# A change to a kernel

A Trainium2 kernel in Tile for eight cores. Each change is traced through the code before it is run; then its result is given, and at the end why.

## The reference

~~~python
import numpy as np
import jax
import jax.numpy as jnp
def _softmax(x, axis=-1):
    return jax.nn.softmax(x, axis=axis)
def _gelu(x):
    return jax.nn.gelu(x, approximate=True)
def _silu(x):
    return jax.nn.silu(x)
def _sigmoid(x):
    return jax.nn.sigmoid(x)
def _layernorm(x, axis=-1, eps=1e-05):
    m = jnp.mean(x, axis=axis, keepdims=True)
    v = jnp.var(x, axis=axis, keepdims=True)
    return (x - m) / jnp.sqrt(v + eps)
def _scatter_add(tgt, idx, src, axis=0):
    return tgt.at[idx].add(src)
def _segment_sum(src, seg, n):
    return jax.ops.segment_sum(src, seg, n)
kernel_name = 'mk_xattn_ffn_d1_seqx_r4_e16a37'
def setup_float32(seed: int=0):
    np.random.seed(seed)
    _w = jnp.asarray
    def _rec_inputs():
        import jax
        import jax.numpy as jnp
        _rk = jax.random.key(0)
        x = -0.0002928 + 1 * jax.random.normal(jax.random.fold_in(_rk, 1), (128, 128, 256), jnp.float32)
        _lenS = 128 - jax.random.randint(jax.random.fold_in(_rk, 7), (128,), 0, max(1, 128 // 4) + 1, jnp.int32)
        _lenS2 = 128 - jax.random.randint(jax.random.fold_in(_rk, 8), (128,), 0, max(1, 128 // 4) + 1, jnp.int32)
        _ctx_1024P = jax.random.normal(jax.random.fold_in(_rk, 11), (128, 16, 256), jnp.float32)
        _ctx_1024c = jax.random.dirichlet(jax.random.fold_in(_rk, 511), 0.3 * jnp.ones((16,), jnp.float32), (128, 128))
        _ctx_1024t = jnp.einsum('bsk,bkd->bsd', _ctx_1024c, _ctx_1024P)
        _ctx_1024t = _ctx_1024t * jax.lax.rsqrt(jnp.mean(jnp.square(_ctx_1024t)) + 1e-12) * 0.953939
        ctx_1024 = -1.39393e-06 + 0.999914 * (_ctx_1024t + 0.3 * jax.random.normal(jax.random.fold_in(_rk, 611), (128, 128, 256), jnp.float32))
        return (x, ctx_1024)
    x, ctx_1024 = _rec_inputs()
    def _L0_xattn_setup():
        import jax, jax.numpy as jnp
        import numpy as np
        B, T, D, H = (2, 512, 256, 16)
        DH = D // H
        key = jax.random.key(0)
        ks = jax.random.split(key, 11)
        s = 1.0 / np.sqrt(D)
        return {'q': jax.random.normal(ks[0], (B, T, D), jnp.float32), 'k': jax.random.normal(ks[1], (B, T, D), jnp.float32), 'v': jax.random.normal(ks[2], (B, T, D), jnp.float32), 'wq_w': jax.random.normal(ks[3], (D, D), jnp.float32) * s, 'wq_b': jnp.zeros((D,), jnp.float32), 'wk_w': jax.random.normal(ks[4], (D, D), jnp.float32) * s, 'wk_b': jnp.zeros((D,), jnp.float32), 'wv_w': jax.random.normal(ks[5], (D, D), jnp.float32) * s, 'wv_b': jnp.zeros((D,), jnp.float32), 'wo_w': jax.random.normal(ks[6], (D, D), jnp.float32) * s, 'wo_b': jnp.zeros((D,), jnp.float32)}
    _L0_xattn_all = _L0_xattn_setup()
    _L0_xattn_in = {k: v for k, v in _L0_xattn_all.items() if k in ('wq_w', 'wq_b', 'wk_w', 'wk_b', 'wv_w', 'wv_b', 'wo_w', 'wo_b')}
    del _L0_xattn_all
    def _L0_ffn_setup():
        import jax, jax.numpy as jnp
        import numpy as np
        B, T, D, E, H = (8, 512, 256, 8, 64)
        LN_EPS = 1e-05
        key = jax.random.key(0)
        ks = jax.random.split(key, 4)
        return {'x': jax.random.normal(ks[0], (B, T, D), dtype=jnp.float32), 'Wg': jax.random.normal(ks[1], (E, D), dtype=jnp.float32) * 0.02, 'ln_scale': jnp.ones((E, D), dtype=jnp.float32), 'ln_bias': jnp.zeros((E, D), dtype=jnp.float32), 'W1': jax.random.normal(ks[2], (E, D, H), dtype=jnp.float32) * 0.02, 'b1': jnp.zeros((E, H), dtype=jnp.float32), 'W2': jax.random.normal(ks[3], (E, H, D), dtype=jnp.float32) * 0.02, 'b2': jnp.zeros((E, D), dtype=jnp.float32)}
    _L0_ffn_all = _L0_ffn_setup()
    _L0_ffn_in = {k: v for k, v in _L0_ffn_all.items() if k in ('Wg', 'ln_scale', 'ln_bias', 'W1', 'b1', 'W2', 'b2')}
    del _L0_ffn_all
    return {'x': x, 'ctx_1024': ctx_1024, 'L0_xattn_wq_w': _L0_xattn_in['wq_w'], 'L0_xattn_wq_b': _L0_xattn_in['wq_b'], 'L0_xattn_wk_w': _L0_xattn_in['wk_w'], 'L0_xattn_wk_b': _L0_xattn_in['wk_b'], 'L0_xattn_wv_w': _L0_xattn_in['wv_w'], 'L0_xattn_wv_b': _L0_xattn_in['wv_b'], 'L0_xattn_wo_w': _L0_xattn_in['wo_w'], 'L0_xattn_wo_b': _L0_xattn_in['wo_b'], 'L0_ffn_Wg': _L0_ffn_in['Wg'], 'L0_ffn_ln_scale': _L0_ffn_in['ln_scale'], 'L0_ffn_ln_bias': _L0_ffn_in['ln_bias'], 'L0_ffn_W1': _L0_ffn_in['W1'], 'L0_ffn_b1': _L0_ffn_in['b1'], 'L0_ffn_W2': _L0_ffn_in['W2'], 'L0_ffn_b2': _L0_ffn_in['b2']}
def reference_float32(x, ctx_1024, L0_xattn_wq_w, L0_xattn_wq_b, L0_xattn_wk_w, L0_xattn_wk_b, L0_xattn_wv_w, L0_xattn_wv_b, L0_xattn_wo_w, L0_xattn_wo_b, L0_ffn_Wg, L0_ffn_ln_scale, L0_ffn_ln_bias, L0_ffn_W1, L0_ffn_b1, L0_ffn_W2, L0_ffn_b2):
    import jax
    import jax.numpy as jnp
    def _L0_xattn_ref(q, k, v, wq_w, wq_b, wk_w, wk_b, wv_w, wv_b, wo_w, wo_b):
        import jax, jax.numpy as jnp
        import numpy as np
        B, T, D, H = (2, 512, 256, 16)
        DH = D // H
        b, t, d = q.shape
        wq = (q @ wq_w.T + wq_b).reshape(b, t, H, DH)
        wk = (k @ wk_w.T + wk_b).reshape(b, t, H, DH)
        wv = (v @ wv_w.T + wv_b).reshape(b, t, H, DH)
        scores = jnp.einsum('bthd,bshd->bhts', wq, wk) / jnp.sqrt(jnp.float32(DH))
        probs = jax.nn.softmax(scores, axis=-1)
        attn = jnp.einsum('bhts,bshd->bthd', probs, wv)
        attn = attn.reshape(b, t, d)
        return attn @ wo_w.T + wo_b
    def _L0_ffn_ref(x, Wg, ln_scale, ln_bias, W1, b1, W2, b2):
        import jax, jax.numpy as jnp
        import numpy as np
        B, T, D, E, H = (8, 512, 256, 8, 64)
        LN_EPS = 1e-05
        Bs, Ts, Ds = x.shape
        xt = x.reshape(Bs * Ts, Ds)
        logits = xt @ Wg.T
        top1 = jnp.argmax(logits, axis=-1)
        mu = jnp.mean(xt, axis=-1, keepdims=True)
        var = jnp.mean(jnp.square(xt - mu), axis=-1, keepdims=True)
        xhat = (xt - mu) * jax.lax.rsqrt(var + LN_EPS)
        n_experts = Wg.shape[0]
        def body(y, p):
            s_e, b_e, w1, bb1, w2, bb2, eid = p
            h = jax.nn.gelu((xhat * s_e + b_e) @ w1 + bb1, approximate=False)
            out = h @ w2 + bb2
            mask = (top1 == eid)[:, None].astype(out.dtype)
            return (y + mask * out, None)
        y0 = jnp.zeros_like(xt)
        y, _ = jax.lax.scan(body, y0, (ln_scale, ln_bias, W1, b1, W2, b2, jnp.arange(n_experts)))
        return y.reshape(Bs, Ts, Ds)
    x = x + _L0_xattn_ref(_layernorm(x, axis=-1), ctx_1024, ctx_1024, L0_xattn_wq_w, L0_xattn_wq_b, L0_xattn_wk_w, L0_xattn_wk_b, L0_xattn_wv_w, L0_xattn_wv_b, L0_xattn_wo_w, L0_xattn_wo_b)
    x = x + _L0_ffn_ref(_layernorm(x, axis=-1), L0_ffn_Wg, L0_ffn_ln_scale, L0_ffn_ln_bias, L0_ffn_W1, L0_ffn_b1, L0_ffn_W2, L0_ffn_b2)
    return x
_drawn_inputs = setup_float32
def setup_float32(seed=0):
    import zlib
    import numpy as np
    out = dict(_drawn_inputs(seed))
    spreads = {'L0_xattn_wq_b': (0.0, 0.327),
     'L0_xattn_wk_b': (0.0, 2.0),
     'L0_xattn_wv_b': (0.0, 0.1),
     'L0_xattn_wo_b': (0.0, 0.1),
     'L0_ffn_ln_scale': (1.0, 0.6),
     'L0_ffn_ln_bias': (0.0, 2.0),
     'L0_ffn_b1': (0.0, 0.8),
     'L0_ffn_b2': (0.0, 0.1)}
    factors = {}
    for name, (base, spread) in spreads.items():
        noise = np.random.default_rng([zlib.crc32(name.encode()), seed]).standard_normal(out[name].shape)
        drawn = base * np.exp(spread * noise) if base else spread * noise
        out[name] = jnp.asarray(drawn.astype(out[name].dtype))
    for name, factor in factors.items():
        out[name] = (out[name] * factor).astype(out[name].dtype)
    return out
def setup_inputs():
    return {k: jnp.asarray(v).astype(jnp.bfloat16) for k, v in setup_float32(0).items()}
def reference(**inputs):
    out = reference_float32(**{k: v.astype(jnp.float32) for k, v in inputs.items()})
    return jax.tree.map(lambda v: v.astype(jnp.bfloat16), out)
~~~

## The kernel

This version passes the check below.

~~~python
from concourse import mybir
from concourse.bass import MemoryType
from concourse.libnrt import PhysicalAddress, get_dma_mask_from_physical, logical_to_physical_core_id
BF = mybir.dt.bfloat16
F32 = mybir.dt.float32
EN = mybir.EngineType
ALU = mybir.AluOpType
ACTF = mybir.ActivationFunctionType
AX = mybir.AxisListType
C8 = ("core_a", "core_b", "hbm")
EPS = 1e-5
BIG = 1e30
PRE = "L0_xattn_"
FF = "L0_ffn_"
def input_shard_spec():
    return {"x": (C8, None, None), "ctx_1024": (C8, None, None)}
def kernel(tc, ins, outs):
    nc = tc.nc
    out = outs[0]
    x_d, c_d = ins["x"], ins["ctx_1024"]
    V, S, T, G = nc.vector, nc.scalar, nc.tensor, nc.gpsimd
    NG, GB = 4, 4
    NB = NG * GB
    from contextlib import ExitStack
    with ExitStack() as es:
        cp = es.enter_context(tc.sbuf_pool(name="const", bufs=1))
        wp = es.enter_context(tc.sbuf_pool(name="work", bufs=2))
        ps = es.enter_context(tc.tile_pool(name="psS", bufs=1, space=MemoryType.PSUM))
        po_p = es.enter_context(tc.tile_pool(name="psO", bufs=1, space=MemoryType.PSUM))
        pm = es.enter_context(tc.tile_pool(name="psM", bufs=3, space=MemoryType.PSUM))
        def mm_tile(shape, dt=F32):
            return pm.tile(shape, dt, tag="M", name="pm")
        xg, cg = [None] * NG, [None] * NG
        def load(g):
            cg[g] = cp.tile([128, GB, 256], BF, name=f"c{g}")
            xg[g] = cp.tile([128, GB, 256], BF, name=f"x{g}")
            nc.sync.dma_start(out=xg[g][:], in_=x_d[GB * g : GB * g + GB].rearrange("b t d -> t b d"))
            nc.sync.dma_start(out=cg[g][:], in_=c_d[GB * g : GB * g + GB].rearrange("b t d -> t b d"))
        load(0)
        wnat = {}
        for nme in ("wk", "wq", "wv", "wo"):
            w = cp.tile([128, 2, 256], BF, name=nme + "_n")
            nc.scalar.dma_start(out=w[:], in_=ins[f"{PRE}{nme}_w"].rearrange("(k p) d -> p k d", p=128))
            wnat[nme] = w
        w1n = cp.tile([128, 2, 8, 64], BF, name="w1n")
        w2n = cp.tile([128, 4, 256], BF, name="w2n")
        sA = cp.tile([128, 256], BF, name="sA")
        sB = cp.tile([128, 256], BF, name="sB")
        b2p = cp.tile([128, 256], BF, name="b2p")
        G.memset(sA[:], 0.0)
        G.memset(sB[:], 0.0)
        G.memset(b2p[:], 0.0)
        bqc = cp.tile([128, 2], BF, name="bqc")
        bvc = cp.tile([128, 2], BF, name="bvc")
        bor = cp.tile([1, 256], BF, name="bor")
        b1r = cp.tile([1, 512], BF, name="b1r")
        nc.scalar.dma_start(out=bqc[:], in_=ins[PRE + "wq_b"].rearrange("(k p) -> p k", p=128))
        load(1)
        load(2)
        load(3)
        nc.sync.dma_start(out=bvc[:], in_=ins[PRE + "wv_b"].rearrange("(k p) -> p k", p=128))
        nc.sync.dma_start(out=bor[:], in_=ins[PRE + "wo_b"].rearrange("(o d) -> o d", o=1))
        for k in range(2):
            nc.sync.dma_start(out=w1n[:, k], in_=ins[FF + "W1"][:, 128 * k : 128 * k + 128, :].rearrange("e p h -> p e h"))
        nc.sync.dma_start(out=w2n[:], in_=ins[FF + "W2"].rearrange("e h d -> (e h) d").rearrange("(k p) d -> p k d", p=128))
        for j in range(4):
            nc.sync.dma_start(out=sA[32 * j : 32 * j + 8, :], in_=ins[FF + "ln_bias"][:, :])
        nc.sync.dma_start(out=sB[0:8, :], in_=ins[FF + "ln_scale"][:, :])
        nc.sync.dma_start(out=sB[32:40, :], in_=ins[FF + "Wg"][:, :])
        nc.sync.dma_start(out=b2p[0:8, :], in_=ins[FF + "b2"][:, :])
        nc.sync.dma_start(out=b1r[:], in_=ins[FF + "b1"].rearrange("(o e) h -> o (e h)", o=1))
        ident = cp.tile([128, 128], BF, name="ident")
        G.memset(ident[:], 0.0)
        G.affine_select(out=ident[:], in_=ident[:], pattern=[[-1, 128]], compare_op=ALU.not_equal,
                        fill=1.0, base=0, channel_multiplier=1)
        mhalf = cp.tile([128, GB], F32, name="mhalf")
        G.memset(mhalf[:], -0.5)
        bot = cp.tile([128, 1], F32, name="bot")
        for j in range(4):
            G.memset(bot[32 * j : 32 * j + 32, :], 1.0)
            G.memset(bot[32 * j : 32 * j + 16, :], 0.0)
        desc = cp.tile([128, GB, 8], F32, name="desc")
        G.iota(desc[:], pattern=[[0, GB], [-1, 8]], base=8, channel_multiplier=0,
               allow_small_or_imprecise_dtypes=True)
        onesr = cp.tile([1, 128], BF, name="onesr")
        G.memset(onesr[:], 1.0)
        selr = cp.tile([1, 128], BF, name="selr")
        G.memset(selr[:], 0.0)
        G.memset(selr[:].rearrange("o (j e) -> o j e", j=4)[:, :, 0:8], 1.0)
        mskw = cp.tile([128, 512], F32, name="mskw")
        G.memset(mskw[:], 0.0)
        for j in range(4):
            sl = mskw[32 * j : 32 * j + 32, :].rearrange("p (e h) -> p e h", e=8)
            G.affine_select(out=sl, in_=sl, pattern=[[-1, 8], [0, 64]], compare_op=ALU.not_equal,
                            fill=BIG, base=-8, channel_multiplier=1)
        va = [cp.tile([128, GB, 16, 17], BF, name=f"va{i}") for i in range(2)]
        for t in va:
            G.memset(t[:, :, :, 16:17], 1.0)
        ohx = [cp.tile([128, GB, 4, 32], BF, name=f"ohx{i}") for i in range(2)]
        for t in ohx:
            G.memset(t[:], 0.0)
        def wT(nme, eng):
            pt = mm_tile([128, 2, 256], BF)
            for m in range(2):
                for k in range(2):
                    T.transpose(pt[:, m, k * 128 : (k + 1) * 128], wnat[nme][:, k, m * 128 : (m + 1) * 128], ident[:])
            w = cp.tile([128, 2, 256], BF, name=nme + "T")
            (S.copy if eng is S else V.tensor_copy)(out=w[:], in_=pt[:])
            return w
        def trans(src, dst, k, eng):
            pt = mm_tile([128, 2, 512], BF)
            for kk in range(2):
                for b in range(GB):
                    T.transpose(pt[:, kk, b * 128 : (b + 1) * 128], src[:, b, kk * 128 : (kk + 1) * 128], ident[:])
                if kk == 0:
                    yield
            (S.copy if eng is S else V.tensor_copy)(out=dst[:], in_=pt[:])
            yield
        def normalize(src, double, dst, eng):
            st = wp.tile([128, GB, 6], F32, name="st")
            mv = wp.tile([128, GB, 2], F32, name="mv")
            rs = wp.tile([128, GB], F32, name="rs")
            for b in range(GB):
                V.bn_stats(out=st[:, b, :], in_=src[:, b, :])
            for b in range(GB):
                V.bn_aggr(out=mv[:, b, :], in_=st[:, b, :])
            s1, s2 = (1.0 + EPS, EPS * EPS) if double else (1.0, EPS)
            G.tensor_scalar(out=rs[:], in0=mv[:, :, 1], scalar1=s1, scalar2=s2, op0=ALU.mult, op1=ALU.add)
            G.tensor_tensor(out=rs[:], in0=rs[:], in1=mhalf[:], op=ALU.pow)
            for b in range(GB):
                eng.tensor_scalar(out=dst[:, b, :], in0=src[:, b, :], scalar1=mv[:, b, 0:1], scalar2=rs[:, b : b + 1],
                                  op0=ALU.subtract, op1=ALU.mult)
        wts = {}
        qT, qo, kT, xres, cTs, xTs, xns = {}, {}, {}, {}, {}, {}, {}
        bqf = cp.tile([128, 2], F32, name="bqf")
        V.tensor_copy(out=bqf[:], in_=bqc[:])
        def A_pre(g):
            xns[g] = wp.tile([128, GB, 256], BF, name="xn")
            normalize(xg[g], False, xns[g], V)
        def A(g):
            cT = wp.tile([128, 2, 512], BF, name="cT")
            yield from trans(cg[g], cT, 0, S if g else V)
            if g == 0:
                wts["wk"] = wT("wk", S)
                yield
            kT[g] = wp.tile([128, 2, 512], BF, name="kT")
            for m in range(2):
                pk = mm_tile([128, 512])
                for k in range(2):
                    T.matmul(pk[:], lhsT=wts["wk"][:, k, m * 128 : (m + 1) * 128], rhs=cT[:, k, :], start=k == 0, stop=k == 1)
                S.copy(out=kT[g][:, m, :], in_=pk[:])
                yield
            if g == 0:
                wts["wq"] = wT("wq", S)
                yield
            xT = wp.tile([128, 2, 512], BF, name="xT")
            yield from trans(xns[g], xT, 0, V)
            qT[g] = wp.tile([128, 2, 512], BF, name="qT")
            qo[g] = wp.tile([128, 2, 512], BF, name="qo")
            for m in range(2):
                pq = mm_tile([128, 512])
                for k in range(2):
                    T.matmul(pq[:], lhsT=wts["wq"][:, k, m * 128 : (m + 1) * 128], rhs=xT[:, k, :], start=k == 0, stop=k == 1)
                V.tensor_scalar(out=qT[g][:, m, :], in0=pq[:], scalar1=bqf[:, m : m + 1], scalar2=None, op0=ALU.add)
                V.tensor_scalar(out=qo[g][:, m, :], in0=qT[g][:, m, :], scalar1=bot[:], scalar2=None, op0=ALU.mult)
                yield
            if g == 0:
                wts["wv"] = wT("wv", S)
                yield
            vt = va[g % 2]
            for b2 in range(GB // 2):
                pv = mm_tile([128, 2, 256])
                for i in range(2):
                    b = 2 * b2 + i
                    for k in range(2):
                        T.matmul(pv[:, i, :], lhsT=cT[:, k, b * 128 : (b + 1) * 128], rhs=wts["wv"][:, k, :], start=k == 0, stop=k == 1)
                S.copy(out=vt[:, 2 * b2 : 2 * b2 + 2, :, 0:16], in_=pv[:].rearrange("p b (h d) -> p b h d", h=16))
                yield
        bo = cp.tile([128, 256], F32, name="bo")
        def prep_o():
            wts["wo"] = wT("wo", S)
            bvb = cp.tile([128, 2, 128], BF, name="bvb")
            G.tensor_copy(out=bvb[:], in_=bvc[:].unsqueeze(2).to_broadcast([128, 2, 128]))
            pb = mm_tile([128, 256])
            for k in range(2):
                T.matmul(pb[:], lhsT=bvb[:, k, :], rhs=wts["wo"][:, k, :], start=k == 0, stop=False)
            T.matmul(pb[:], lhsT=onesr[:], rhs=bor[:], start=False, stop=True)
            S.copy(out=bo[:], in_=pb[:])
            yield
        lnT = cp.tile([128, 2, 2, 128], BF, name="lnT")
        w1s = cp.tile([128, 2, 8, 64], BF, name="w1s")
        em = cp.tile([128, 512], BF, name="em")
        def prep_f():
            pt = mm_tile([128, 2, 2, 128], BF)
            for k in range(2):
                T.transpose(pt[:, 0, k, :], sA[:, k * 128 : (k + 1) * 128], ident[:])
                T.transpose(pt[:, 1, k, :], sB[:, k * 128 : (k + 1) * 128], ident[:])
            S.copy(out=lnT[:], in_=pt[:])
            yield
            for k in range(2):
                G.tensor_tensor(out=w1s[:, k], in0=w1n[:, k], in1=lnT[:, 1, k, 0:8].unsqueeze(2).to_broadcast([128, 8, 64]), op=ALU.mult)
            pr = mm_tile([128, 512])
            for k in range(2):
                T.matmul(pr[:], lhsT=lnT[:, 0, k, :], rhs=w1n[:, k].rearrange("p e h -> p (e h)"), start=k == 0, stop=False)
            T.matmul(pr[:], lhsT=selr[:], rhs=b1r[:], start=False, stop=True)
            V.tensor_tensor(out=em[:], in0=pr[:], in1=mskw[:], op=ALU.add)
            yield
        def mkres(g):
            xres[g] = wp.tile([128, GB, 256], F32, name="xres")
            G.tensor_tensor(out=xres[g][:], in0=xg[g][:], in1=bo[:].unsqueeze(1).to_broadcast([128, GB, 256]), op=ALU.add)
        rec = cp.tile([128, NB, 16], F32, name="rec")
        x1, ans, pts, pos = {}, {}, {}, {}
        exps, gelus = {}, {}
        def scores(n):
            g, b = divmod(n, GB)
            bs = slice(b * 128, (b + 1) * 128)
            sp = [ps.tile([128, 2, 4, 128], F32, tag=f"S{hx}", name="sp") for hx in range(2)]
            for m in range(2):
                for p in range(2):
                    for j in range(4):
                        r = slice(32 * j, 32 * j + (32 if p else 16))
                        q = qo[g] if p else qT[g]
                        T.matmul(sp[j // 2][:, j % 2, 2 * m + p, :], lhsT=kT[g][r, m, bs], rhs=q[r, m, bs], start=True, stop=True,
                                 tile_position=(32 * j, 0))
            pts[n] = []
            for hx in range(2):
                pt = wp.tile([128, 2, 4, 128], BF, name=f"pt{hx}")
                e = S.activation(out=pt[:], in_=sp[hx][:], func=ACTF.Exp, scale=0.25)
                exps.setdefault(g, []).append(e)
                pts[n].append(pt)
        def av(n, hx):
            g, b = divmod(n, GB)
            if hx == 0:
                pos[n] = po_p.tile([128, 16, 17], F32, tag="O", name="po")
            for si in range(2):
                for mp in range(4):
                    h = (mp // 2) * 8 + 2 * (2 * hx + si) + mp % 2
                    T.matmul(pos[n][:, h, :], lhsT=pts[n][hx][:, si, mp, :], rhs=va[g % 2][:, b, h, :], start=True, stop=True)
            if hx == 1:
                if b == 0:
                    ans[g] = wp.tile([128, GB, 256], BF, name="an")
                rb = rec[:, n, :]
                V.reciprocal(out=rb, in_=pos[n][:, :, 16])
                V.tensor_tensor(out=ans[g][:, b, :].rearrange("p (h d) -> p h d", h=16), in0=pos[n][:, :, 0:16],
                                in1=rb.unsqueeze(2).to_broadcast([128, 16, 16]), op=ALU.mult)
        hTs, oTs, obs, hids = {}, {}, {}, {}
        def W(g):
            anT = wp.tile([128, 2, 512], BF, name="anT")
            yield from trans(ans[g], anT, 0, V)
            x1[g] = wp.tile([128, GB, 256], BF, name="x1", bufs=4)
            for b2 in range(GB // 2):
                pw = mm_tile([128, 2, 256])
                for i in range(2):
                    b = 2 * b2 + i
                    for k in range(2):
                        T.matmul(pw[:, i, :], lhsT=anT[:, k, b * 128 : (b + 1) * 128], rhs=wts["wo"][:, k, :], start=k == 0, stop=k == 1)
                V.tensor_tensor(out=x1[g][:, 2 * b2 : 2 * b2 + 2, :], in0=pw[:], in1=xres[g][:, 2 * b2 : 2 * b2 + 2, :], op=ALU.add)
                yield
            xh = wp.tile([128, GB, 256], BF, name="xh")
            normalize(x1[g], True, xh, V)
            yield
            yield
            hT = hTs[g] = wp.tile([128, 2, 512], BF, name="hT", bufs=3)
            yield from trans(xh, hT, 0, V)
            pl = mm_tile([128, GB, 8])
            for b in range(GB):
                for k in range(2):
                    T.matmul(pl[:, b, :], lhsT=hT[:, k, b * 128 : (b + 1) * 128], rhs=lnT[:, 1, k, 32:40], start=k == 0, stop=k == 1)
            mx = wp.tile([128, GB], F32, name="mx")
            eq = wp.tile([128, GB, 8], F32, name="eq")
            V.tensor_reduce(out=mx[:], in_=pl[:], axis=AX.X, op=ALU.max)
            V.tensor_tensor(out=eq[:], in0=pl[:], in1=mx[:].unsqueeze(2).to_broadcast([128, GB, 8]), op=ALU.is_ge)
            V.tensor_tensor(out=eq[:], in0=eq[:], in1=desc[:], op=ALU.mult)
            V.tensor_reduce(out=mx[:], in_=eq[:], axis=AX.X, op=ALU.max)
            oh = wp.tile([128, GB, 8], F32, name="oh")
            V.tensor_tensor(out=oh[:], in0=eq[:], in1=mx[:].unsqueeze(2).to_broadcast([128, GB, 8]), op=ALU.is_equal)
            ox = ohx[g % 2]
            V.tensor_copy(out=ox[:, :, :, 0:8], in_=oh[:].unsqueeze(2).to_broadcast([128, GB, 4, 8]))
            V.tensor_scalar(out=ox[:, :, :, 8:16], in0=ox[:, :, :, 0:8], scalar1=-1.0, scalar2=None, op0=ALU.add)
            yield
            yield
            po = mm_tile([128, 512], BF)
            for b in range(GB):
                T.transpose(po[:, b * 128 : (b + 1) * 128], ox[:, b].rearrange("p j e -> p (j e)"), ident[:])
            oT = oTs[g] = wp.tile([128, 512], BF, name="oT", bufs=3)
            V.tensor_copy(out=oT[:], in_=po[:])
            yield
        def F1(g):
            hid = hids[g] = wp.tile([128, 4, 512], BF, name="hid")
            ph = [ps.tile([128, 2, 512], F32, tag=f"S{i}", name="ph") for i in range(2)]
            gelus[g] = []
            for mt in range(4):
                r = slice(32 * mt, 32 * mt + 32)
                T.matmul(ph[mt // 2][:, mt % 2, :], lhsT=em[r, mt * 128 : (mt + 1) * 128], rhs=oTs[g][r, :], start=True, stop=False, tile_position=(32 * mt, 0))
            for mt in range(4):
                for k in range(2):
                    T.matmul(ph[mt // 2][:, mt % 2, :], lhsT=w1s[:, k].rearrange("p e h -> p (e h)")[:, mt * 128 : (mt + 1) * 128], rhs=hTs[g][:, k, :], start=False, stop=k == 1)
                if mt % 2:
                    ge = S.activation(out=hid[:, mt - 1 : mt + 1, :], in_=ph[mt // 2][:], func=ACTF.Gelu)
                    gelus[g].append(ge)
                yield
        def F2(g):
            ob = wp.tile([128, GB, 256], BF, name="ob", bufs=4)
            obs[g] = ob
            for b2 in range(GB // 2):
                pf = mm_tile([128, 2, 256])
                for i in range(2):
                    b = 2 * b2 + i
                    bs = slice(b * 128, (b + 1) * 128)
                    T.matmul(pf[:, i, :], lhsT=oTs[g][:, bs], rhs=b2p[:], start=True, stop=False)
                    for kt in range(4):
                        T.matmul(pf[:, i, :], lhsT=hids[g][:, kt, bs], rhs=w2n[:, kt, :], start=False, stop=kt == 3)
                    yield
                V.tensor_tensor(out=ob[:, 2 * b2 : 2 * b2 + 2, :], in0=pf[:], in1=x1[g][:, 2 * b2 : 2 * b2 + 2, :], op=ALU.add)
            send(g)
        big = cp.tile([128, 7, NB, 256], BF, name="big")
        es.enter_context(nc.named_scope("main"))
        cc = es.enter_context(tc.collective(replica_groups=[list(range(8))], shared_outs=[big[:]], sems=NG))
        def send(g):
            gs = slice(GB * g, GB * g + GB)
            for arm in tc.SwitchCoreId([EN.Pool, EN.SP]):
                r = arm.logical % 8
                base = arm.logical - r
                if r == 0:
                    tot = 0
                    for rr in range(1, 8):
                        pp = logical_to_physical_core_id(base + rr, arm.node_id_4, trn_type="TRN2")
                        tot += bin(get_dma_mask_from_physical(pp, arm.pa.phys)).count("1")
                    if g == 0:
                        cc.wait_entry_barrier(synchronizes=[big[:]])
                    nc.sync.dma_start(out=out[gs].rearrange("b t d -> t b d"), in_=obs[g][:])
                    cc.wait_inc(cc.sems[g], tot, acquire=[big[:, :, gs, :]])
                    for rr in range(1, 8):
                        o = NB * rr + GB * g
                        nc.sync.dma_start(out=out[o : o + GB].rearrange("b t d -> t b d"), in_=big[:, rr - 1, gs, :])
                else:
                    tp = logical_to_physical_core_id(base, arm.node_id_4, trn_type="TRN2")
                    pa = PhysicalAddress.from_phys(tp, node_id=arm.node_id_4)
                    cc.remote_dma(big[:, r - 1, gs, :], obs[g][:], remote_sem=cc.sems[g], pid=pa.pnc, routing_id=pa.rid,
                                  dma_engine_mask=get_dma_mask_from_physical(arm.pa.phys, tp))
        def after(a, b):
            tc.add_manual_dep(a.ins, b.ins.name,
                              mybir.DependencyInfo(mybir.DependencyClass.NoSync, mybir.DependencyReason.DATA), reason="table order")
        def run(*gens):
            for gen in gens:
                for _ in gen:
                    pass
        def chain(*gens):
            for gen in gens:
                yield from gen
        def steps(ns, filler, per):
            def take(k):
                for _ in range(k):
                    if next(filler, "end") == "end":
                        return
            for n in ns:
                scores(n)
                if n:
                    av(n - 1, 1)
                take(per)
                av(n, 0)
                take(per)
            for _ in filler:
                pass
        def last_av(n):
            av(n, 1)
            yield
        A_pre(0)
        run(A(0), prep_o())
        A_pre(1)
        mkres(0)
        steps(range(0, 4), chain(A(1), prep_f()), 2)
        A_pre(2)
        mkres(1)
        A_pre(3)
        steps(range(4, 8), chain(A(2), W(0)), 3)
        mkres(2)
        steps(range(8, 12), chain(W(1), A(3)), 3)
        mkres(3)
        run(F1(0), F1(1))
        after(gelus[0][0], exps[2][-1])
        steps(range(12, 16), chain(F2(0), F2(1), W(2)), 3)
        after(exps[3][0], gelus[1][-1])
        run(last_av(15))
        run(F1(2), W(3), F2(2), F1(3), F2(3))
        after(gelus[2][0], exps[3][-1])
~~~

## The check

Each version is built for the chip and then run in the instruction-level simulator with its race detector on. The run must end, and the outputs must be finite and agree with the reference within bounds. A version can fail by a data race, a semaphore race, a deadlock, NaN or inf, wrong values, a read of memory that it has not written, or a refusal by the build. The simulator fills memory that was never written with NaN and refuses most reads of bytes that still belong to an earlier tile. Tile gives a tile its slot at its first write; tiles of one tag take their slots in the order in which the code first writes them, while other ready work may be reordered; a deadlock over slots is found when the kernel is built. The race detector takes semaphore waits and drains, with what follows from them, as order. Queue order serves between TensorE's matmuls and transposes, except in the row-tile case below; on another engine it does not order a compute instruction's write after an earlier compute instruction's read, whatever the distance. It also counts as data races, when nothing orders them, two engines on one PSUM bank and 32-partition quadrant, reads included; two matmuls from different row tiles of one tiling mode into one bank and quadrant; and two Pool instructions in which different Q7 cores both read or both write the same 16 partitions, the cores being counted from each operand's start partition. A wait on an engine's compute instruction covers its earlier compute instructions. Most reads of SBUF or PSUM bytes last written under another tensor's name are refused, padding included.

## Change 1, to the kernel above

~~~diff
--- before.py
+++ after.py
@@ -19,7 +19,8 @@
     out = outs[0]
     x_d, c_d = ins["x"], ins["ctx_1024"]
     V, S, T, G = nc.vector, nc.scalar, nc.tensor, nc.gpsimd
-    NG, GB = 4, 4
+    NG, GB = 8, 2
+    GT = GB * 128
     NB = NG * GB
     from contextlib import ExitStack
     with ExitStack() as es:
@@ -37,6 +38,13 @@
             nc.sync.dma_start(out=xg[g][:], in_=x_d[GB * g : GB * g + GB].rearrange("b t d -> t b d"))
             nc.sync.dma_start(out=cg[g][:], in_=c_d[GB * g : GB * g + GB].rearrange("b t d -> t b d"))
         load(0)
+        ident = cp.tile([128, 128], BF, name="ident")
+        G.memset(ident[:], 0.0)
+        G.affine_select(out=ident[:], in_=ident[:], pattern=[[-1, 128]], compare_op=ALU.not_equal,
+                        fill=1.0, base=0, channel_multiplier=1)
+        warm = cp.tile([1, 2], F32, name="warm")
+        G.memset(warm[:], 0.0)
+        S.activation(out=warm[:, 1:2], in_=warm[:, 0:1], func=ACTF.Exp)
         wnat = {}
         for nme in ("wk", "wq", "wv", "wo"):
             w = cp.tile([128, 2, 256], BF, name=nme + "_n")
@@ -47,32 +55,29 @@
         sA = cp.tile([128, 256], BF, name="sA")
         sB = cp.tile([128, 256], BF, name="sB")
         b2p = cp.tile([128, 256], BF, name="b2p")
-        G.memset(sA[:], 0.0)
-        G.memset(sB[:], 0.0)
-        G.memset(b2p[:], 0.0)
         bqc = cp.tile([128, 2], BF, name="bqc")
         bvc = cp.tile([128, 2], BF, name="bvc")
         bor = cp.tile([1, 256], BF, name="bor")
         b1r = cp.tile([1, 512], BF, name="b1r")
-        nc.scalar.dma_start(out=bqc[:], in_=ins[PRE + "wq_b"].rearrange("(k p) -> p k", p=128))
+        nc.sync.dma_start(out=bqc[:], in_=ins[PRE + "wq_b"].rearrange("(k p) -> p k", p=128))
         load(1)
-        load(2)
-        load(3)
         nc.sync.dma_start(out=bvc[:], in_=ins[PRE + "wv_b"].rearrange("(k p) -> p k", p=128))
         nc.sync.dma_start(out=bor[:], in_=ins[PRE + "wo_b"].rearrange("(o d) -> o d", o=1))
+        load(2)
         for k in range(2):
             nc.sync.dma_start(out=w1n[:, k], in_=ins[FF + "W1"][:, 128 * k : 128 * k + 128, :].rearrange("e p h -> p e h"))
-        nc.sync.dma_start(out=w2n[:], in_=ins[FF + "W2"].rearrange("e h d -> (e h) d").rearrange("(k p) d -> p k d", p=128))
-        for j in range(4):
-            nc.sync.dma_start(out=sA[32 * j : 32 * j + 8, :], in_=ins[FF + "ln_bias"][:, :])
+        G.memset(sA[:], 0.0)
+        G.memset(sB[:], 0.0)
+        G.memset(b2p[:], 0.0)
+        nc.sync.dma_start(out=sA[0:8, :], in_=ins[FF + "ln_bias"][:, :])
         nc.sync.dma_start(out=sB[0:8, :], in_=ins[FF + "ln_scale"][:, :])
         nc.sync.dma_start(out=sB[32:40, :], in_=ins[FF + "Wg"][:, :])
         nc.sync.dma_start(out=b2p[0:8, :], in_=ins[FF + "b2"][:, :])
         nc.sync.dma_start(out=b1r[:], in_=ins[FF + "b1"].rearrange("(o e) h -> o (e h)", o=1))
-        ident = cp.tile([128, 128], BF, name="ident")
-        G.memset(ident[:], 0.0)
-        G.affine_select(out=ident[:], in_=ident[:], pattern=[[-1, 128]], compare_op=ALU.not_equal,
-                        fill=1.0, base=0, channel_multiplier=1)
+        load(3)
+        nc.sync.dma_start(out=w2n[:], in_=ins[FF + "W2"].rearrange("e h d -> (e h) d").rearrange("(k p) d -> p k d", p=128))
+        for g in range(4, NG):
+            load(g)
         mhalf = cp.tile([128, GB], F32, name="mhalf")
         G.memset(mhalf[:], -0.5)
         bot = cp.tile([128, 1], F32, name="bot")
@@ -86,17 +91,16 @@
         G.memset(onesr[:], 1.0)
         selr = cp.tile([1, 128], BF, name="selr")
         G.memset(selr[:], 0.0)
-        G.memset(selr[:].rearrange("o (j e) -> o j e", j=4)[:, :, 0:8], 1.0)
+        G.memset(selr[:, 0:8], 1.0)
         mskw = cp.tile([128, 512], F32, name="mskw")
         G.memset(mskw[:], 0.0)
-        for j in range(4):
-            sl = mskw[32 * j : 32 * j + 32, :].rearrange("p (e h) -> p e h", e=8)
-            G.affine_select(out=sl, in_=sl, pattern=[[-1, 8], [0, 64]], compare_op=ALU.not_equal,
-                            fill=BIG, base=-8, channel_multiplier=1)
-        va = [cp.tile([128, GB, 16, 17], BF, name=f"va{i}") for i in range(2)]
+        mv3 = mskw[:].rearrange("p (e h) -> p e h", e=8)
+        G.affine_select(out=mv3, in_=mv3, pattern=[[-1, 8], [0, 64]], compare_op=ALU.not_equal,
+                        fill=BIG, base=-8, channel_multiplier=1)
+        va = [cp.tile([128, GB, 16, 17], BF, name=f"va{i}") for i in range(3)]
         for t in va:
             G.memset(t[:, :, :, 16:17], 1.0)
-        ohx = [cp.tile([128, GB, 4, 32], BF, name=f"ohx{i}") for i in range(2)]
+        ohx = [cp.tile([128, GB, 128], BF, name=f"ohx{i}") for i in range(3)]
         for t in ohx:
             G.memset(t[:], 0.0)
         def wT(nme, eng):
@@ -108,7 +112,7 @@
             (S.copy if eng is S else V.tensor_copy)(out=w[:], in_=pt[:])
             return w
         def trans(src, dst, k, eng):
-            pt = mm_tile([128, 2, 512], BF)
+            pt = mm_tile([128, 2, GT], BF)
             for kk in range(2):
                 for b in range(GB):
                     T.transpose(pt[:, kk, b * 128 : (b + 1) * 128], src[:, b, kk * 128 : (kk + 1) * 128], ident[:])
@@ -138,36 +142,36 @@
             xns[g] = wp.tile([128, GB, 256], BF, name="xn")
             normalize(xg[g], False, xns[g], V)
         def A(g):
-            cT = wp.tile([128, 2, 512], BF, name="cT")
+            cT = wp.tile([128, 2, GT], BF, name="cT")
             yield from trans(cg[g], cT, 0, S if g else V)
             if g == 0:
                 wts["wk"] = wT("wk", S)
                 yield
-            kT[g] = wp.tile([128, 2, 512], BF, name="kT")
+            kT[g] = wp.tile([128, 2, GT], BF, name="kT", bufs=3)
+            pk = mm_tile([128, 2, GT])
             for m in range(2):
-                pk = mm_tile([128, 512])
                 for k in range(2):
-                    T.matmul(pk[:], lhsT=wts["wk"][:, k, m * 128 : (m + 1) * 128], rhs=cT[:, k, :], start=k == 0, stop=k == 1)
-                S.copy(out=kT[g][:, m, :], in_=pk[:])
-                yield
+                    T.matmul(pk[:, m], lhsT=wts["wk"][:, k, m * 128 : (m + 1) * 128], rhs=cT[:, k, :], start=k == 0, stop=k == 1)
+            S.copy(out=kT[g][:], in_=pk[:])
+            yield
             if g == 0:
                 wts["wq"] = wT("wq", S)
                 yield
-            xT = wp.tile([128, 2, 512], BF, name="xT")
+            xT = wp.tile([128, 2, GT], BF, name="xT")
             yield from trans(xns[g], xT, 0, V)
-            qT[g] = wp.tile([128, 2, 512], BF, name="qT")
-            qo[g] = wp.tile([128, 2, 512], BF, name="qo")
+            qT[g] = wp.tile([128, 2, GT], BF, name="qT", bufs=3)
+            qo[g] = wp.tile([128, 2, GT], BF, name="qo", bufs=3)
+            pq = mm_tile([128, 2, GT])
             for m in range(2):
-                pq = mm_tile([128, 512])
                 for k in range(2):
-                    T.matmul(pq[:], lhsT=wts["wq"][:, k, m * 128 : (m + 1) * 128], rhs=xT[:, k, :], start=k == 0, stop=k == 1)
-                V.tensor_scalar(out=qT[g][:, m, :], in0=pq[:], scalar1=bqf[:, m : m + 1], scalar2=None, op0=ALU.add)
-                V.tensor_scalar(out=qo[g][:, m, :], in0=qT[g][:, m, :], scalar1=bot[:], scalar2=None, op0=ALU.mult)
-                yield
+                    T.matmul(pq[:, m], lhsT=wts["wq"][:, k, m * 128 : (m + 1) * 128], rhs=xT[:, k, :], start=k == 0, stop=k == 1)
+            V.tensor_tensor(out=qT[g][:], in0=pq[:], in1=bqf[:].unsqueeze(2).to_broadcast([128, 2, GT]), op=ALU.add)
+            V.tensor_scalar(out=qo[g][:], in0=qT[g][:], scalar1=bot[:], scalar2=None, op0=ALU.mult)
+            yield
             if g == 0:
                 wts["wv"] = wT("wv", S)
                 yield
-            vt = va[g % 2]
+            vt = va[g % 3]
             for b2 in range(GB // 2):
                 pv = mm_tile([128, 2, 256])
                 for i in range(2):
@@ -206,7 +210,7 @@
             V.tensor_tensor(out=em[:], in0=pr[:], in1=mskw[:], op=ALU.add)
             yield
         def mkres(g):
-            xres[g] = wp.tile([128, GB, 256], F32, name="xres")
+            xres[g] = wp.tile([128, GB, 256], F32, name="xres", bufs=3)
             G.tensor_tensor(out=xres[g][:], in0=xg[g][:], in1=bo[:].unsqueeze(1).to_broadcast([128, GB, 256]), op=ALU.add)
         rec = cp.tile([128, NB, 16], F32, name="rec")
         x1, ans, pts, pos = {}, {}, {}, {}
@@ -235,7 +239,7 @@
             for si in range(2):
                 for mp in range(4):
                     h = (mp // 2) * 8 + 2 * (2 * hx + si) + mp % 2
-                    T.matmul(pos[n][:, h, :], lhsT=pts[n][hx][:, si, mp, :], rhs=va[g % 2][:, b, h, :], start=True, stop=True)
+                    T.matmul(pos[n][:, h, :], lhsT=pts[n][hx][:, si, mp, :], rhs=va[g % 3][:, b, h, :], start=True, stop=True)
             if hx == 1:
                 if b == 0:
                     ans[g] = wp.tile([128, GB, 256], BF, name="an")
@@ -245,9 +249,9 @@
                                 in1=rb.unsqueeze(2).to_broadcast([128, 16, 16]), op=ALU.mult)
         hTs, oTs, obs, hids = {}, {}, {}, {}
         def W(g):
-            anT = wp.tile([128, 2, 512], BF, name="anT")
+            anT = wp.tile([128, 2, GT], BF, name="anT")
             yield from trans(ans[g], anT, 0, V)
-            x1[g] = wp.tile([128, GB, 256], BF, name="x1", bufs=4)
+            x1[g] = wp.tile([128, GB, 256], BF, name="x1", bufs=8)
             for b2 in range(GB // 2):
                 pw = mm_tile([128, 2, 256])
                 for i in range(2):
@@ -260,7 +264,7 @@
             normalize(x1[g], True, xh, V)
             yield
             yield
-            hT = hTs[g] = wp.tile([128, 2, 512], BF, name="hT", bufs=3)
+            hT = hTs[g] = wp.tile([128, 2, GT], BF, name="hT", bufs=6)
             yield from trans(xh, hT, 0, V)
             pl = mm_tile([128, GB, 8])
             for b in range(GB):
@@ -274,33 +278,31 @@
             V.tensor_reduce(out=mx[:], in_=eq[:], axis=AX.X, op=ALU.max)
             oh = wp.tile([128, GB, 8], F32, name="oh")
             V.tensor_tensor(out=oh[:], in0=eq[:], in1=mx[:].unsqueeze(2).to_broadcast([128, GB, 8]), op=ALU.is_equal)
-            ox = ohx[g % 2]
-            V.tensor_copy(out=ox[:, :, :, 0:8], in_=oh[:].unsqueeze(2).to_broadcast([128, GB, 4, 8]))
-            V.tensor_scalar(out=ox[:, :, :, 8:16], in0=ox[:, :, :, 0:8], scalar1=-1.0, scalar2=None, op0=ALU.add)
-            yield
-            yield
-            po = mm_tile([128, 512], BF)
+            ox = ohx[g % 3]
+            V.tensor_copy(out=ox[:, :, 0:8], in_=oh[:])
+            V.tensor_scalar(out=ox[:, :, 8:16], in0=oh[:], scalar1=-1.0, scalar2=None, op0=ALU.add)
+            yield
+            yield
+            po = mm_tile([128, GT], BF)
             for b in range(GB):
-                T.transpose(po[:, b * 128 : (b + 1) * 128], ox[:, b].rearrange("p j e -> p (j e)"), ident[:])
-            oT = oTs[g] = wp.tile([128, 512], BF, name="oT", bufs=3)
+                T.transpose(po[:, b * 128 : (b + 1) * 128], ox[:, b], ident[:])
+            oT = oTs[g] = wp.tile([128, GT], BF, name="oT", bufs=6)
             V.tensor_copy(out=oT[:], in_=po[:])
             yield
         def F1(g):
-            hid = hids[g] = wp.tile([128, 4, 512], BF, name="hid")
-            ph = [ps.tile([128, 2, 512], F32, tag=f"S{i}", name="ph") for i in range(2)]
+            hid = hids[g] = wp.tile([128, 4, GT], BF, name="hid", bufs=3)
+            ph = ps.tile([128, 4, GT], F32, tag=f"S{g % 2}", name="ph")
             gelus[g] = []
             for mt in range(4):
-                r = slice(32 * mt, 32 * mt + 32)
-                T.matmul(ph[mt // 2][:, mt % 2, :], lhsT=em[r, mt * 128 : (mt + 1) * 128], rhs=oTs[g][r, :], start=True, stop=False, tile_position=(32 * mt, 0))
-            for mt in range(4):
+                T.matmul(ph[:, mt, :], lhsT=em[:, mt * 128 : (mt + 1) * 128], rhs=oTs[g][:], start=True, stop=False)
                 for k in range(2):
-                    T.matmul(ph[mt // 2][:, mt % 2, :], lhsT=w1s[:, k].rearrange("p e h -> p (e h)")[:, mt * 128 : (mt + 1) * 128], rhs=hTs[g][:, k, :], start=False, stop=k == 1)
-                if mt % 2:
-                    ge = S.activation(out=hid[:, mt - 1 : mt + 1, :], in_=ph[mt // 2][:], func=ACTF.Gelu)
-                    gelus[g].append(ge)
-                yield
+                    T.matmul(ph[:, mt, :], lhsT=w1s[:, k].rearrange("p e h -> p (e h)")[:, mt * 128 : (mt + 1) * 128], rhs=hTs[g][:, k, :], start=False, stop=k == 1)
+                if mt == 1:
+                    yield
+            gelus[g].append(S.activation(out=hid[:], in_=ph[:], func=ACTF.Gelu))
+            yield
         def F2(g):
-            ob = wp.tile([128, GB, 256], BF, name="ob", bufs=4)
+            ob = wp.tile([128, GB, 256], BF, name="ob", bufs=8)
             obs[g] = ob
             for b2 in range(GB // 2):
                 pf = mm_tile([128, 2, 256])
@@ -348,6 +350,14 @@
         def chain(*gens):
             for gen in gens:
                 yield from gen
+        def mix(*gens):
+            gens = list(gens)
+            while gens:
+                for gen in list(gens):
+                    if next(gen, "end") == "end":
+                        gens.remove(gen)
+                    else:
+                        yield
         def steps(ns, filler, per):
             def take(k):
                 for _ in range(k):
@@ -365,22 +375,28 @@
         def last_av(n):
             av(n, 1)
             yield
+        def grp(g, *gens, per=4):
+            if g + 2 < NG:
+                A_pre(g + 2)
+            if g + 1 < NG:
+                mkres(g + 1)
+            parts = [A(g + 1)] if g + 1 < NG else []
+            steps(range(GB * g, GB * g + GB), mix(*parts, *gens), per)
         A_pre(0)
         run(A(0), prep_o())
         A_pre(1)
         mkres(0)
-        steps(range(0, 4), chain(A(1), prep_f()), 2)
-        A_pre(2)
-        mkres(1)
-        A_pre(3)
-        steps(range(4, 8), chain(A(2), W(0)), 3)
-        mkres(2)
-        steps(range(8, 12), chain(W(1), A(3)), 3)
-        mkres(3)
-        run(F1(0), F1(1))
-        after(gelus[0][0], exps[2][-1])
-        steps(range(12, 16), chain(F2(0), F2(1), W(2)), 3)
-        after(exps[3][0], gelus[1][-1])
+        grp(0, prep_f())
+        for g in range(1, 5):
+            grp(g, W(g - 1))
+        run(mix(chain(F1(0), F1(1)), W(4)))
+        run(mix(chain(F1(2), F1(3)), chain(F2(0), F2(1))))
+        after(gelus[0][0], exps[4][-1])
+        grp(5, chain(F2(2), F2(3)))
+        grp(6, W(5))
+        grp(7, W(6))
+        after(exps[5][0], gelus[3][-1])
         run(last_av(15))
-        run(F1(2), W(3), F2(2), F1(3), F2(3))
-        after(gelus[2][0], exps[3][-1])
+        run(mix(chain(F1(4), F1(5), F2(4), F1(6), F2(5), F2(6)), W(7)))
+        run(F1(7), F2(7))
+        after(gelus[4][0], exps[7][-1])
~~~

### Trace

1. Hunks in order.
 - `NG, GB = 8, 2`, `GT = 256`: group count, all per-group shapes, and `sems=NG` goes to 8.
 - `ident` moves up; a new `warm` [1,2] F32 tile gets an Exp.
 - DMA and memset order changes; `sA` is filled in rows 0:8 only.
 - `selr[:, 0:8]`; `mskw` by one affine_select; `va` and `ohx` become three tiles each, with `ohx` [128,2,128].
 - `trans` PSUM tile becomes [128,2,256]; `pk` and `pq` become one tile [128,2,256] each; `kT`, `qT`, `qo` get bufs=3.
 - `xres` bufs=3, x1 8, hT and oT 6, hid 3, ob 8.
 - `F1` uses one `ph` [128,4,256] in tag S{g%2} and full 128-row matmuls.
 - `mix` and `grp` are new; the driver at the end is rewritten.

2. Startup. `warm[:, 0:1]` is written by `G.memset(warm[:], 0.0)` before the Exp reads it, and the output is the other column. `ident` is written before its first transpose. The memsets of `sA`, `sB`, `b2p` still precede the DMAs that overwrite part of them. These close.

3. Is the expert mask still right with one affine_select over 128 partitions? The value is p - e - 8, zero only at p = e + 8, so rows 8..15 hold BIG for their expert and rows 16..127 stay zero. `pr` rows 0..7 hold the bias product plus `b1`; the others are zero because `sA` and `selr` are zero there. `ox` columns 0:8 hold the one-hot, 8:16 the one-hot minus one, 16:128 the memset zeros. The 128-row product gives the bias for the chosen expert and -1e30 for the rest. Values close.

4. PSUM. `sp` and `ph` are 4096 B, two banks each, in S0 and S1: four banks. `po` is 16·17·4 = 1088 B, one bank; `psM` has three. Total eight. Could `ph` lose partial sums, with mt 0 and 1 in one bank? The Trainium skill's page on PSUM says a starting matmul clears the written-bits of the whole bank in its quadrants. In `F1` mt=0 receives its start and both k matmuls before mt=1 starts, so no group is open at the clear. The same holds for `pk[:, m]` and `pq[:, m]` (512 fp32, one bank, m outermost). `F1` no longer uses row tiles, so no row-tile conflict arises there.

5. `V.tensor_tensor(out=qT[g][:], in0=pq[:], in1=bqf...)` has one PSUM input and one SBUF input, which the PSUM page allows. The broadcast [128,2,256] gives bias column m to half m, as before.

6. Tag slots in the regular part. In `grp(g)`, `mkres(g+1)` needs the slot of xres(g-2), last read by W(g-2) in grp(g-1). `A(g+1)` takes the slot of kT(g-2), whose scores ran in grp(g-2). `va[(g+1)%3]` was last read for group g-2 by the first `av(n - 1, 1)` of grp(g-1). For `hid`, hid3 reuses hid0: in `mix(chain(F1(2), F1(3)), chain(F2(0), F2(1)))`, trips 1 and 2 emit F2(0)'s matmuls and trip 4 emits F1(3)'s Gelu, after hid0's last read. oT6 in grp(7) reuses oT0, read last in F2(0). No slot cycle is seen.

7. Table order. gelus[0][0] after exps[4][-1], exps[5][0] after gelus[3][-1], gelus[4][0] after exps[7][-1]: each edge runs forward in code order, so no cycle.

8. Exchange. `send(g)` runs g = 0..7; `gs` is two batches, core 0 writes rows `NB * rr + GB * g`, and `cc.sems[g]` exists for each. `wait_entry_barrier` still runs at g = 0, the first send. Each semaphore serves one group.

9. Who writes `ans[g]` before `W(g)` reads it? `av(n, hx)` writes `ans[g][:, b, :]` only under `if hx == 1`. `steps` emits `av(n - 1, 1)` after `scores(n)` and `av(n, 0)` in the same trip. With GB=2, group g has n = 2g and 2g+1, so the second half of `ans[g]` is emitted by `av(2g+1, 1)` in the first trip of the next group.
 - First: grp(1), n=2: `scores(2)`, then `av(1, 1)`, then `take`, where `W(0)` starts. Both halves precede the read.
 - Middle: grp(4), n=8: `av(7, 1)` completes ans[3], then W(3). n=9: `av(8, 1)` creates ans[4] and writes b=0; `av(9, 0)` follows; the filler drains. `av(9, 1)` is not emitted in grp(4).

10. What follows grp(4)? `run(mix(chain(F1(0), F1(1)), W(4)))`. `W(4)` begins with `trans(ans[g], anT, 0, V)`, whose loop `for b in range(GB)` transposes `src[:, b, kk * 128 : ...]` for b = 0 and b = 1. At this point does any emitted line write `ans[4][:, 1, :]`? `last_av` is called only for 15, and `av(9, 1)` comes from grp(5), trip n=10, after both runs. So the transposes of b=1 are recorded before the write. Dependencies are built from access history in trace order: the later write becomes a write after this read, so no reordering can supply the data.

11. What those bytes hold: tag `an` has bufs=2, so ans[4] takes the slot used by ans[0] and ans[2]. Its block b=1 (bytes 512..1023 per partition) was last written under ans[2]. The simulator refuses a read of bytes that belong to an earlier tile, in most cases. The former driver ran W(2) inside `steps(range(12, 16), ...)`, after `av(11, 1)`. W(5), W(6) and W(7) are in order: W(5) follows av(11,1) at n=12, W(6) follows av(13,1), and W(7) follows `last_av(15)`. Only W(4) is misplaced.

12. Weighing. Steps 2 to 8 gave no failure. Step 10 is certain on every schedule, on every core: the read of `ans[4][:, 1, :]` precedes its only writer and meets ans[2]'s leftover bytes. Wrong values in group 4 would follow only if that read were let through. The forecast is a refused read of stale tile memory.

Verdict before the run: it reads memory that it has not written, or goes out of bounds (chance of passing: 3 in 100).

### Result

The version gave wrong values.

~~~text
AssertionError: relative error 1.623502e-01 > 2e-2
assert 0.16235018410076985 < 0.02
~~~

## Trying a fix

Step 10 found it: `W(4)` transposes `ans[4][:, 1, :]` before `av(9, 1)` writes it. The read was let through, so batch 9 of each core likely used ans[2]'s leftovers and 0.16235 exceeded 2e-2. `W(4)` must follow grp(5)'s first `av(n - 1, 1)`.

~~~diff
--- before.py
+++ after.py
@@ -390,8 +390,8 @@
         for g in range(1, 5):
             grp(g, W(g - 1))
-        run(mix(chain(F1(0), F1(1)), W(4)))
+        run(F1(0), F1(1))
         run(mix(chain(F1(2), F1(3)), chain(F2(0), F2(1))))
         after(gelus[0][0], exps[4][-1])
-        grp(5, chain(F2(2), F2(3)))
+        grp(5, chain(W(4), F2(2), F2(3)))
         grp(6, W(5))
         grp(7, W(6))
~~~

In grp(5), trip n=10 emits `av(9, 1)` before the filler starts, so both halves of ans[4] are written first. `W(4)` drains before `mkres(7)` takes xres4's slot and before ans[6] is created. Chaining it with F2 keeps two generators in the mix, so at most two `M` tiles are open across yields, with three slots. Gelu and Exp order is unchanged. The remaining risk is a second value error that the first hid. Chance of passing: 90 in 100.

The patched version passed the check.

The pass confirms that emitting `av(9, 1)` before `W(4)` suffices; the patched version was not run on a chip. The patch cures the order and no longer emits `W(4)` interleaved with `F1(0)` and `F1(1)`. Emitting `av(9, 1)` before that `run`, and not again in grp(5), would also put the write first. The order inside `chain(W(4), F2(2), F2(3))` was not tested alone, and the run does not show whose leftover bytes were read.

## Why change 1 failed

Tile takes its dependencies from the order in which the code emits the lines, so a write emitted after a read can only wait for that read and never supplies it. A chip would be harmed too, since the program itself reads too early. In the original kernel `W(2)` ran inside `steps(range(12, 16), ...)`, after `av(11, 1)` at n=12, and that placement protected its read.

The trace in hindsight. Steps 9 and 10 found the cause. Step 12 went wrong in applying "The simulator refuses a read of bytes that belong to an earlier tile, in most cases." It took this read for one that is refused, while the check says only that the simulator refuses most reads of such bytes.

Some printed facts left room for another outcome. The check's last sentence says that most reads of bytes last written under another tensor's name are refused, not that all are. The bytes had likely been written before, under ans[2], so no NaN fill was there to be met. Which reads the simulator lets through is not shown beyond this, so why this one passed stays open. The two runs together show only that the early read ended in wrong values and that the patched version passes.

Step 12 then forecast a refusal and left wrong values as merely conditional.

To carry over. When a change regroups a software-pipelined loop or moves its consumers, check for each consumer, inside the step loop or outside it, that the trailing stage of the last item it reads is already emitted. A half-written tile in a reused slot can yield finite stale values instead of a refusal, since only most reads of an earlier tile's bytes are refused.
